# Software-pipelining the expert stage across block and expert boundaries: peeled expert loops, deferred last output step, deferred row accumulation and weight refill

A Trainium2 kernel in raw Bass, reviewed for correctness before it was run.

## The reference

~~~python
import numpy as np
import jax
import jax.numpy as jnp
def _softmax(x, axis=-1):
    return jax.nn.softmax(x, axis=axis)
def _gelu(x):
    return jax.nn.gelu(x, approximate=True)
def _silu(x):
    return jax.nn.silu(x)
def _sigmoid(x):
    return jax.nn.sigmoid(x)
def _layernorm(x, axis=-1, eps=1e-05):
    m = jnp.mean(x, axis=axis, keepdims=True)
    v = jnp.var(x, axis=axis, keepdims=True)
    return (x - m) / jnp.sqrt(v + eps)
def _scatter_add(tgt, idx, src, axis=0):
    return tgt.at[idx].add(src)
def _segment_sum(src, seg, n):
    return jax.ops.segment_sum(src, seg, n)
kernel_name = 'mk_decoder_preln_d1_seqx_r4_f0c4bc'
def setup_inputs(seed: int=0):
    np.random.seed(seed)
    _w = jnp.asarray
    def _rec_inputs():
        import jax
        import jax.numpy as jnp
        _rk = jax.random.key(seed)
        x = -0.000125 + 0.9999 * jax.random.normal(jax.random.fold_in(_rk, 1), (16, 256, 512), jnp.float32)
        _lenS = 256 - jax.random.randint(jax.random.fold_in(_rk, 7), (16,), 0, max(1, 256 // 4) + 1, jnp.int32)
        _lenS2 = 256 - jax.random.randint(jax.random.fold_in(_rk, 8), (16,), 0, max(1, 256 // 4) + 1, jnp.int32)
        _ctx_2048P = jax.random.normal(jax.random.fold_in(_rk, 11), (16, 16, 512), jnp.float32)
        _ctx_2048c = jax.random.dirichlet(jax.random.fold_in(_rk, 511), 0.3 * jnp.ones((16,), jnp.float32), (16, 256))
        _ctx_2048t = jnp.einsum('bsk,bkd->bsd', _ctx_2048c, _ctx_2048P)
        _ctx_2048t = _ctx_2048t * jax.lax.rsqrt(jnp.mean(jnp.square(_ctx_2048t)) + 1e-12) * 0.953939
        ctx_2048 = -1.52775e-05 + 0.999936 * (_ctx_2048t + 0.3 * jax.random.normal(jax.random.fold_in(_rk, 611), (16, 256, 512), jnp.float32))
        return (x, ctx_2048)
    x, ctx_2048 = _rec_inputs()
    def _L0_attn_setup():
        import jax, jax.numpy as jnp
        import numpy as np
        DIM = 512
        N_HEADS = 32
        N_KV_HEADS = 8
        HEAD_DIM = DIM // N_HEADS
        ROPE_BASE = 10000.0
        BATCH = 2
        SEQ = 512
        def _rope_cos_sin(seq_len, dtype=jnp.float32):
            inv_freq = 1.0 / ROPE_BASE ** (jnp.arange(0, HEAD_DIM, 2, dtype=jnp.float32) / HEAD_DIM)
            pos = jnp.arange(seq_len, dtype=jnp.float32)
            freqs = pos[:, None] * inv_freq[None, :]
            return (jnp.cos(freqs).astype(dtype), jnp.sin(freqs).astype(dtype))
        def _apply_rope(x, cos, sin):
            cos = cos[None, None, :, :]
            sin = sin[None, None, :, :]
            x_even = x[..., ::2]
            x_odd = x[..., 1::2]
            rot_even = x_even * cos - x_odd * sin
            rot_odd = x_even * sin + x_odd * cos
            out = jnp.stack((rot_even, rot_odd), axis=-1)
            return out.reshape(x.shape)
        key = jax.random.key(seed)
        ks = jax.random.split(key, 5)
        s = 0.02
        return {'x': jax.random.normal(ks[0], (BATCH, SEQ, DIM), dtype=jnp.float32), 'wq': jax.random.normal(ks[1], (DIM, N_HEADS * HEAD_DIM), dtype=jnp.float32) * s, 'wk': jax.random.normal(ks[2], (DIM, N_KV_HEADS * HEAD_DIM), dtype=jnp.float32) * s, 'wv': jax.random.normal(ks[3], (DIM, N_KV_HEADS * HEAD_DIM), dtype=jnp.float32) * s, 'wo': jax.random.normal(ks[4], (DIM, DIM), dtype=jnp.float32) * s}
    _L0_attn_all = _L0_attn_setup()
    _L0_attn_in = {k: v for k, v in _L0_attn_all.items() if k in ('wq', 'wk', 'wv', 'wo')}
    del _L0_attn_all
    def _L0_xattn_setup():
        import jax, jax.numpy as jnp
        import numpy as np
        B, DIM1, DIM2, LATENT, T = (16, 256, 256, 128, 512)
        LN_EPS = 1e-05
        key = jax.random.key(seed)
        ks = jax.random.split(key, 8)
        def xavier(k, shape):
            fan_out, fan_in = shape
            std = float(np.sqrt(2.0 / (fan_in + fan_out)))
            return jax.random.normal(k, shape, dtype=jnp.float32) * std
        return {'input1': jax.random.normal(ks[0], (B, DIM1, T), dtype=jnp.float32), 'input2': jax.random.normal(ks[1], (B, DIM2, T), dtype=jnp.float32), 'theta_w': xavier(ks[2], (LATENT, DIM2)), 'theta_b': jnp.zeros((LATENT,), jnp.float32), 'phi_w': xavier(ks[3], (LATENT, DIM1)), 'phi_b': jnp.zeros((LATENT,), jnp.float32), 'g_w': xavier(ks[4], (LATENT, DIM1)), 'g_b': jnp.zeros((LATENT,), jnp.float32), 'ln_gamma': jnp.ones((LATENT, T), jnp.float32), 'ln_beta': jnp.zeros((LATENT, T), jnp.float32), 'out_w': xavier(ks[5], (DIM2, LATENT)), 'out_b': jnp.zeros((DIM2,), jnp.float32)}
    _L0_xattn_all = _L0_xattn_setup()
    _L0_xattn_in = {k: v for k, v in _L0_xattn_all.items() if k in ('theta_w', 'theta_b', 'phi_w', 'phi_b', 'g_w', 'g_b', 'ln_gamma', 'ln_beta', 'out_w', 'out_b')}
    del _L0_xattn_all
    def _L0_ffn_setup():
        import jax, jax.numpy as jnp
        import numpy as np
        import math
        D_MODEL = 512
        D_FF = 2048
        NUM_EXPERTS = 8
        TOP_K = 2
        CAPACITY_FACTOR = 1.25
        BATCH, SEQ = (4, 512)
        def _moe_forward(x, Wg, w1, w2):
            B, T, d = x.shape
            S = B * T
            E, K = (NUM_EXPERTS, TOP_K)
            C = math.ceil(CAPACITY_FACTOR * S * K / E)
            xr = x.reshape(S, d)
            probs = jax.nn.softmax(xr @ Wg, axis=-1)
            gate_vals, expert_idx = jax.lax.top_k(probs, K)
            flat_e = expert_idx.reshape(-1)
            oh = jax.nn.one_hot(flat_e, E, dtype=jnp.int32)
            pos = jnp.sum((jnp.cumsum(oh, axis=0) - 1) * oh, axis=1)
            kept = pos < C
            i = jnp.arange(S * K)
            slot = i % K * S + i // K
            sentinel = S * K
            pos_w = jnp.where(kept, pos, C)
            dispatch_mask = jnp.full((E, C), sentinel, dtype=jnp.int32)
            dispatch_mask = dispatch_mask.at[flat_e, pos_w].set(slot.astype(jnp.int32), mode='drop')
            combine_weights = (gate_vals * kept.reshape(S, K)).T
            dispatched = xr[dispatch_mask.reshape(-1) % S].reshape(E, C, d)
            h = jax.nn.relu(jnp.einsum('ecd,edf->ecf', dispatched, w1))
            expert_out = jnp.einsum('ecf,efd->ecd', h, w2)
            rerouted = jnp.zeros((S * K + 1, d), dtype=expert_out.dtype)
            rerouted = rerouted.at[dispatch_mask.reshape(-1)].set(expert_out.reshape(-1, d))
            rerouted = rerouted[:-1].reshape(K, S, d)
            out = jnp.einsum('ks,ksm->sm', combine_weights, rerouted)
            return out.reshape(B, T, d)
        key = jax.random.key(seed)
        k1, k2, k3, k4 = jax.random.split(key, 4)
        x = jax.random.normal(k1, (BATCH, SEQ, D_MODEL), dtype=jnp.float32)
        Wg = jax.random.normal(k2, (D_MODEL, NUM_EXPERTS), dtype=jnp.float32) * 0.02
        w1 = jax.random.normal(k3, (NUM_EXPERTS, D_MODEL, D_FF), dtype=jnp.float32) * 0.02
        w2 = jax.random.normal(k4, (NUM_EXPERTS, D_FF, D_MODEL), dtype=jnp.float32) * 0.02
        return {'x': x, 'Wg': Wg, 'w1': w1, 'w2': w2}
    _L0_ffn_all = _L0_ffn_setup()
    _L0_ffn_in = {k: v for k, v in _L0_ffn_all.items() if k in ('Wg', 'w1', 'w2')}
    del _L0_ffn_all
    return {'x': x, 'ctx_2048': ctx_2048, 'L0_attn_wq': _L0_attn_in['wq'], 'L0_attn_wk': _L0_attn_in['wk'], 'L0_attn_wv': _L0_attn_in['wv'], 'L0_attn_wo': _L0_attn_in['wo'], 'L0_xattn_theta_w': _L0_xattn_in['theta_w'], 'L0_xattn_theta_b': _L0_xattn_in['theta_b'], 'L0_xattn_phi_w': _L0_xattn_in['phi_w'], 'L0_xattn_phi_b': _L0_xattn_in['phi_b'], 'L0_xattn_g_w': _L0_xattn_in['g_w'], 'L0_xattn_g_b': _L0_xattn_in['g_b'], 'L0_xattn_ln_gamma': _L0_xattn_in['ln_gamma'], 'L0_xattn_ln_beta': _L0_xattn_in['ln_beta'], 'L0_xattn_out_w': _L0_xattn_in['out_w'], 'L0_xattn_out_b': _L0_xattn_in['out_b'], 'L0_ffn_Wg': _L0_ffn_in['Wg'], 'L0_ffn_w1': _L0_ffn_in['w1'], 'L0_ffn_w2': _L0_ffn_in['w2']}
def reference(x, ctx_2048, L0_attn_wq, L0_attn_wk, L0_attn_wv, L0_attn_wo, L0_xattn_theta_w, L0_xattn_theta_b, L0_xattn_phi_w, L0_xattn_phi_b, L0_xattn_g_w, L0_xattn_g_b, L0_xattn_ln_gamma, L0_xattn_ln_beta, L0_xattn_out_w, L0_xattn_out_b, L0_ffn_Wg, L0_ffn_w1, L0_ffn_w2):
    import jax
    import jax.numpy as jnp
    def _L0_attn_ref(x, wq, wk, wv, wo):
        import jax, jax.numpy as jnp
        import numpy as np
        DIM = 512
        N_HEADS = 32
        N_KV_HEADS = 8
        HEAD_DIM = DIM // N_HEADS
        ROPE_BASE = 10000.0
        BATCH = 2
        SEQ = 512
        def _rope_cos_sin(seq_len, dtype=jnp.float32):
            inv_freq = 1.0 / ROPE_BASE ** (jnp.arange(0, HEAD_DIM, 2, dtype=jnp.float32) / HEAD_DIM)
            pos = jnp.arange(seq_len, dtype=jnp.float32)
            freqs = pos[:, None] * inv_freq[None, :]
            return (jnp.cos(freqs).astype(dtype), jnp.sin(freqs).astype(dtype))
        def _apply_rope(x, cos, sin):
            cos = cos[None, None, :, :]
            sin = sin[None, None, :, :]
            x_even = x[..., ::2]
            x_odd = x[..., 1::2]
            rot_even = x_even * cos - x_odd * sin
            rot_odd = x_even * sin + x_odd * cos
            out = jnp.stack((rot_even, rot_odd), axis=-1)
            return out.reshape(x.shape)
        b, s, _ = x.shape
        q = (x @ wq).reshape(b, s, N_HEADS, HEAD_DIM).transpose(0, 2, 1, 3)
        k = (x @ wk).reshape(b, s, N_KV_HEADS, HEAD_DIM).transpose(0, 2, 1, 3)
        v = (x @ wv).reshape(b, s, N_KV_HEADS, HEAD_DIM).transpose(0, 2, 1, 3)
        cos, sin = _rope_cos_sin(s, x.dtype)
        q = _apply_rope(q, cos, sin)
        k = _apply_rope(k, cos, sin)
        rep = N_HEADS // N_KV_HEADS
        if rep > 1:
            k = jnp.repeat(k, rep, axis=1)
            v = jnp.repeat(v, rep, axis=1)
        scores = jnp.einsum('bhqd,bhkd->bhqk', q, k) / HEAD_DIM ** 0.5
        causal = jnp.tril(jnp.ones((s, s), dtype=bool))
        scores = jnp.where(causal[None, None], scores, -jnp.inf)
        probs = jax.nn.softmax(scores, axis=-1)
        out = jnp.einsum('bhqk,bhkd->bhqd', probs, v)
        out = out.transpose(0, 2, 1, 3).reshape(b, s, DIM)
        return out @ wo
    def _L0_xattn_ref(input1, input2, theta_w, theta_b, phi_w, phi_b, g_w, g_b, ln_gamma, ln_beta, out_w, out_b):
        import jax, jax.numpy as jnp
        import numpy as np
        B, DIM1, DIM2, LATENT, T = (16, 256, 256, 128, 512)
        LN_EPS = 1e-05
        theta_x = jnp.einsum('ld,bdt->btl', theta_w, input2) + theta_b
        phi_x = jnp.einsum('ld,bdt->blt', phi_w, input1) + phi_b[:, None]
        scores = jnp.einsum('btl,bls->bts', theta_x, phi_x)
        p = jax.nn.softmax(scores, axis=-1)
        g_x = jnp.einsum('ld,bdt->btl', g_w, input1) + g_b
        t_x = jnp.einsum('bts,bsl->blt', p, g_x)
        mu = jnp.mean(t_x, axis=(1, 2), keepdims=True)
        var = jnp.var(t_x, axis=(1, 2), keepdims=True)
        h = (t_x - mu) * jax.lax.rsqrt(var + LN_EPS) * ln_gamma + ln_beta
        h = jax.nn.relu(h)
        w_t = jnp.einsum('ol,blt->bot', out_w, h) + out_b[None, :, None]
        return w_t + input2
    def _L0_ffn_ref(x, Wg, w1, w2):
        import jax, jax.numpy as jnp
        import numpy as np
        import math
        D_MODEL = 512
        D_FF = 2048
        NUM_EXPERTS = 8
        TOP_K = 2
        CAPACITY_FACTOR = 1.25
        BATCH, SEQ = (4, 512)
        def _moe_forward(x, Wg, w1, w2):
            B, T, d = x.shape
            S = B * T
            E, K = (NUM_EXPERTS, TOP_K)
            C = math.ceil(CAPACITY_FACTOR * S * K / E)
            xr = x.reshape(S, d)
            probs = jax.nn.softmax(xr @ Wg, axis=-1)
            gate_vals, expert_idx = jax.lax.top_k(probs, K)
            flat_e = expert_idx.reshape(-1)
            oh = jax.nn.one_hot(flat_e, E, dtype=jnp.int32)
            pos = jnp.sum((jnp.cumsum(oh, axis=0) - 1) * oh, axis=1)
            kept = pos < C
            i = jnp.arange(S * K)
            slot = i % K * S + i // K
            sentinel = S * K
            pos_w = jnp.where(kept, pos, C)
            dispatch_mask = jnp.full((E, C), sentinel, dtype=jnp.int32)
            dispatch_mask = dispatch_mask.at[flat_e, pos_w].set(slot.astype(jnp.int32), mode='drop')
            combine_weights = (gate_vals * kept.reshape(S, K)).T
            dispatched = xr[dispatch_mask.reshape(-1) % S].reshape(E, C, d)
            h = jax.nn.relu(jnp.einsum('ecd,edf->ecf', dispatched, w1))
            expert_out = jnp.einsum('ecf,efd->ecd', h, w2)
            rerouted = jnp.zeros((S * K + 1, d), dtype=expert_out.dtype)
            rerouted = rerouted.at[dispatch_mask.reshape(-1)].set(expert_out.reshape(-1, d))
            rerouted = rerouted[:-1].reshape(K, S, d)
            out = jnp.einsum('ks,ksm->sm', combine_weights, rerouted)
            return out.reshape(B, T, d)
        return _moe_forward(x, Wg, w1, w2)
    x = x + _L0_attn_ref(_layernorm(x, axis=-1), L0_attn_wq, L0_attn_wk, L0_attn_wv, L0_attn_wo)
    x = x + _L0_xattn_ref(_layernorm(x, axis=-1), ctx_2048, L0_xattn_theta_w, L0_xattn_theta_b, L0_xattn_phi_w, L0_xattn_phi_b, L0_xattn_g_w, L0_xattn_g_b, L0_xattn_ln_gamma, L0_xattn_ln_beta, L0_xattn_out_w, L0_xattn_out_b)
    x = x + _L0_ffn_ref(_layernorm(x, axis=-1), L0_ffn_Wg, L0_ffn_w1, L0_ffn_w2)
    return x
_drawn_inputs = setup_inputs
def setup_inputs(seed=0):
    import zlib
    import numpy as np
    out = dict(_drawn_inputs(seed))
    spreads = {'L0_xattn_theta_b': (0.0, 0.1),
     'L0_xattn_phi_b': (0.0, 0.8),
     'L0_xattn_g_b': (0.0, 0.1),
     'L0_xattn_ln_gamma': (1.0, 0.2),
     'L0_xattn_ln_beta': (0.0, 0.1),
     'L0_xattn_out_b': (0.0, 0.1)}
    factors = {'L0_attn_wq': 5.563, 'L0_attn_wk': 5.5}
    for name, (base, spread) in spreads.items():
        noise = np.random.default_rng([zlib.crc32(name.encode()), seed]).standard_normal(out[name].shape)
        drawn = base * np.exp(spread * noise) if base else spread * noise
        out[name] = jnp.asarray(drawn.astype(out[name].dtype))
    for name, factor in factors.items():
        out[name] = (out[name] * factor).astype(out[name].dtype)
    return out
~~~

## The kernel before

This version passed the check below.

Parts that the change does not touch are left out, as marked.

~~~python
from contextlib import ExitStack
import concourse.bass as bass
from concourse import mybir
F32 = mybir.dt.float32
F32R = mybir.dt.float32r
BF16 = mybir.dt.bfloat16
I32 = mybir.dt.int32
ALU = mybir.AluOpType
ACT = mybir.ActivationFunctionType
AX = mybir.AxisListType
P = 128
B, S, D = 16, 256, 512
NT = B * S // P
TPB = S // P
KD = D // P
H, G, HD = 32, 8, 16
REP = H // G
KVW = G * HD
QKV = D + 2 * KVW
VW = HD + 8
LAT = 128
E, FF, TOPK = 8, 2048, 2
CAP = (5 * B * S * TOPK) // (4 * E)
NF = FF // P
SLOTS = E * CAP
BLK = CAP // 2
BT = BLK // P
ST = SLOTS // P
EPS = 1e-5
MASKED = -1e30
ONE = 1
CH = 4
def wait(eng, sem, value):
    if not (isinstance(value, int) and value <= 0):
        eng.wait_ge(sem, ONE + value)
def wait_apart(eng, sem, value, passed, start=ONE):
    if not (isinstance(value, int) and value <= 0):
        eng.wait_ge(sem, start + value).then_inc(passed, 1)
def f32(ap):
    return ap.bitcast(F32)
class Scope:
# ... lines 42 to 53 left out
    def sb(self, name, shape, dt=F32):
        return self.ctx.enter_context(self.nc.sbuf_tensor(name, shape, dt))
    def ps(self, name, shape, dt=F32):
        return self.ctx.enter_context(self.nc.psum_tensor(name, shape, dt))
    def sem(self, name):
        self.sems.append(self.nc.alloc_semaphore(name))
        return self.sems[-1]
    def zero_sem(self, name):
        self.zero_sems.append(self.nc.alloc_semaphore(name))
        return self.zero_sems[-1]
    def credit(self):
# ... lines 65 to 67 left out
        self.nc.all_engine_barrier()
def split_passes(eng, out, lhs, rhs, first=True, last=True, **kw):
    eng.matmul(out, lhs[0], rhs[0], start=first, stop=False, **kw)
    eng.matmul(out, lhs[0], rhs[1], start=False, stop=False, **kw)
    return eng.matmul(out, lhs[1], rhs[0], start=False, stop=last, **kw)
def stage_constants(nc, io, t):
    with Scope(nc) as s:
# ... lines 75 to 119 left out
        def _(dve):
            dve.wait_ge(raw_loaded, ONE + 16 * len(names))
            for i, n in enumerate(names):
                dve.wait_ge(hi_done, ONE + i + 1)
                dve.tensor_tensor(t[n][1][:], raw[n][:], f32(t[n][0][:]), ALU.subtract).then_inc(lo_done, 1)
def stage_qkv(nc, io, t):
    with Scope(nc) as s:
# ... lines 127 to 146 left out
        steps = NT // CH
        def turns(eng, first, turn):
            first()
            turn(0, True, True)
# ... lines 151 to 188 left out
        def _(act):
            def split_hi(n, c):
                act.wait_ge(xT_ready, ONE + n + 1)
                wait(act, proj_ready, n - CH + 1)
# ... lines 193 to 207 left out
        def _(dve):
# ... lines 209 to 214 left out
            def normalise(j, c):
# ... lines 216 to 218 left out
                dve.tensor_scalar(xn[:, c, :], x[:, c, :], mv[:, c, 0:1], rstd[:, c:c + 1],
                                  ALU.subtract, ALU.mult).then_inc(xn_ready, 1)
            def split_lo(n, c):
                dve.wait_ge(xh_ready, ONE + n + 1)
                dve.tensor_tensor(xl[c][:].rearrange("p k n -> p (k n)"), xT[c % 2][:],
                                  f32(xh[c][:]).rearrange("p k n -> p (k n)"), ALU.subtract).then_inc(xl_ready, 1)
            def first():
                dve.memset(t["v"][:], 1.0).then_inc(v_done, 1)
# ... lines 227 to 284 left out
def stage_attention(nc, t):
    with Scope(nc) as s:
        R = 2
# ... lines 288 to 308 left out
        def _(pool):
            with pool.Fori(0, B) as b:
                for g in range(G):
# ... lines 312 to 317 left out
                    for u in range(TPB):
# ... lines 319 to 327 left out
                        pool.tensor_tensor(qs[:, :, :, 1, :], q4, f32(qs[:, :, :, 0, :]),
                                           ALU.subtract).then_inc(sm["stack_ready"], 1)
                        wait_apart(pool, sm["q_hi"], 4 * n + 2 * u + 2, passed_pool)
                        pool.tensor_tensor(ks[:, :, 1, :, :], k4, f32(ks[:, :, 0, :, :]),
                                           ALU.subtract).then_inc(sm["stack_ready"], 1)
        def slots(eng, slot, first):
            first()
            slot(0, 0, True, True, False)
# ... lines 336 to 489 left out
def stage_out_proj(nc, io, t):
    with Scope(nc) as s:
# ... lines 492 to 506 left out
        steps = NT // CH
        def turns(eng, first, turn):
            first()
            turn(0, True)
# ... lines 511 to 546 left out
        def _(act):
            def split_hi(n, c):
                act.wait_ge(sm["turned"], ONE + n + 1)
                wait(act, sm["y_ready"], n - CH + 1)
# ... lines 551 to 560 left out
        def _(dve):
            def split_lo(n, c):
                dve.wait_ge(sm["hi"], ONE + n + 1)
                dve.tensor_tensor(al[c][:].rearrange("p k n -> p (k n)"), aT[c][:],
                                  f32(ah[c][:]).rearrange("p k n -> p (k n)"), ALU.subtract).then_inc(sm["lo"], 1)
            def first():
                for c in range(CH):
# ... lines 568 to 605 left out
def stage_cross(nc, io, t):
    CB = 2
    NTT = D // P
    SCORE_BANK = (3, 0, 1, 2)
    with Scope(nc) as s:
# ... lines 611 to 650 left out
        bias_of = {"theta": "theta_b", "phi": "phi_b", "g": None}
        def turns(eng, front, middle, tail):
            front(0)
            with eng.Fori(0, steps - 1) as j:
# ... lines 655 to 681 left out
        def _(pool):
            def front(j):
                for c in chains:
                    n = CB * j + c
                    wait_apart(pool, sm["ctx_hi"], n + 1, sm["passed_pool"])
                    pool.tensor_tensor(R1[c][:, 2:4, :], ctx_in[c][:], f32(R1[c][:, 0:2, :]),
                                       ALU.subtract).then_inc(sm["ctx_lo"], 1)
            def middle(j):
                for c in chains:
# ... lines 691 to 714 left out
        def _(act):
# ... lines 716 to 755 left out
            def tail(j, ahead):
# ... lines 757 to 766 left out
                for c in chains:
                    n = CB * j + c
                    act.wait_ge(sm["scaled"], ONE + n + 1)
                    act.activation(R3[c][:, 0, :], prob[c][:, 2, :], ACT.Relu).then_inc(sm["h_hi"], 1)
                if ahead:
                    latent_hi(j + 1, "g")
# ... lines 773 to 785 left out
        def _(dve):
            def norm_input(j, c):
                n = CB * j + c
                for u in range(TPB):
                    dve.tensor_scalar(xin[c][:, u, :], t["act"][:, TPB * n + u, :],
                                      t["mean1"][:, TPB * n + u, :], t["rstd1"][:, TPB * n + u, :],
                                      ALU.subtract, ALU.mult).then_inc(sm["xin"], 1)
            def xin_lo(j, c):
                n = CB * j + c
# ... lines 795 to 797 left out
            def latent_lo(j, name):
                r2, at, bias = r2_of[name], bank_of[name], bias_of[name]
                for c in chains:
# ... lines 801 to 806 left out
                    else:
                        dve.tensor_tensor(R2[c][:, r2 + 1, :], bank[c][at][:], f32(R2[c][:, r2, :]),
                                          ALU.subtract).then_inc(sm[name + "_lo"], 1)
            def front(j):
                for c in chains:
# ... lines 812 to 816 left out
            def middle(j):
                def maximum(c, i):
                    n = CB * j + c
                    dve.wait_ge(sm["scores"], ONE + NTT * n + i + 1)
                    dve.tensor_reduce(mx[:, c, i:i + 1], bank[c][SCORE_BANK[i]][:], AX.X, ALU.max)\
                        .then_inc(sm["max"], 1)
                    dve.wait_ge(sm["max"], ONE + NTT * n + i + 1)
                    dve.tensor_scalar(nmx[:, c, i:i + 1], mx[:, c, i:i + 1], -1.0, None, ALU.mult)\
                        .then_inc(sm["neg_max"], 1)
# ... lines 826 to 845 left out
            def tail(j, ahead):
# ... lines 847 to 873 left out
                for c in chains:
                    n = CB * j + c
                    dve.scalar_tensor_tensor(prob[c][:, 1, :], prob[c][:, 0, :], gmv[:, c, 0:1], t["gamma"][:],
                                             ALU.subtract, ALU.mult).then_inc(sm["centred"], 1)
                for c in chains:
                    n = CB * j + c
# ... lines 880 to 885 left out
                for c in chains:
                    n = CB * j + c
                    dve.wait_ge(sm["h_hi"], ONE + n + 1)
                    dve.scalar_tensor_tensor(R3[c][:, 1, :], prob[c][:, 2, :], 0.0, f32(R3[c][:, 0, :]),
                                             ALU.max, ALU.subtract).then_inc(sm["h_lo"], 1)
                if ahead:
                    latent_lo(j + 1, "g")
# ... lines 893 to 907 left out
                for c in chains:
                    n = CB * j + c
                    dve.wait_ge(sm["rstd"], ONE + n + 1)
                    for u in range(TPB):
                        dve.tensor_scalar(prob[c][:, u, :], res[c][:, u, :], mv[:, c, u, 0:1], rstd[:, c, u:u + 1],
                                          ALU.subtract, ALU.mult).then_inc(sm["xn3"], 1)
                if ahead:
                    latent_lo(j + 1, "theta")
                for c in chains:
                    n = CB * j + c
                    for u in range(TPB):
                        dve.wait_ge(sm["x3_hi"], ONE + TPB * n + u + 1)
                        dve.tensor_tensor(R3[c][:, 2 + u, :], bank[c][u][:], f32(R3[c][:, u, :]),
                                          ALU.subtract).then_inc(sm["x3_lo"], 1)
                for c in chains:
                    n = CB * j + c
# ... lines 924 to 929 left out
        def _(pe):
# ... lines 931 to 939 left out
            def phi(j):
                for c in chains:
                    n = CB * j + c
                    pe.wait_ge(sm["xin_lo"], ONE + n + 1)
                    for k in range(TPB):
                        m = split_passes(pe, bank[c][3][:], [w[:, k, :] for w in t["phi_w"]],
                                         (R1[c][:, 4 + k, :], R1[c][:, 6 + k, :]), k == 0, k == TPB - 1)
                    m.then_inc(sm["phi"], 1)
            def g(j):
                for c in chains:
                    n = CB * j + c
                    for i in range(NTT):
                        for k in range(TPB):
                            m = split_passes(pe, bank[c][2][:, i * P:(i + 1) * P],
                                             (R1[c][:, 4 + k, i * P:(i + 1) * P], R1[c][:, 6 + k, i * P:(i + 1) * P]),
                                             [w[:, k, :] for w in t["g_w"]], k == 0, k == TPB - 1)
# ... lines 956 to 960 left out
            def middle(j):
                for c in chains:
# ... lines 963 to 965 left out
                    for i in range(NTT):
                        if i == 1:
                            wait(pe, sm["lgT_kept"], n + 1 - CB)
                            wait(pe, sm["logits_kept"], n + 1 - CB)
                        m = split_passes(pe, bank[c][SCORE_BANK[i]][:],
                                         (R2[c][:, 0, i * P:(i + 1) * P], R2[c][:, 1, i * P:(i + 1) * P]),
                                         (R2[c][:, 2, :], R2[c][:, 3, :]))
# ... lines 973 to 981 left out
                for c in chains:
                    n = CB * j + c
                    for i in range(NTT):
                        pe.wait_ge(sm["pT_lo"], ONE + NTT * n + i + 1)
                        m = split_passes(pe, bank[c][0][:],
                                         (R2[c][:, 4, i * P:(i + 1) * P], R2[c][:, 5, i * P:(i + 1) * P]),
                                         (R1[c][:, i, :], R1[c][:, NTT + i, :]), i == 0, i == NTT - 1)
                    m.then_inc(sm["tx"], 1)
            def tail(j, ahead):
                for c in chains:
                    n = CB * j + c
                    pe.wait_ge(sm["row_m2"], ONE + n + 1)
                    pe.matmul(bank[c][1][:, 0:2], t["avg"][:], pmv[:, c, :], start=True, stop=True)\
                        .then_inc(sm["all_moments"], 1)
                if ahead:
                    phi(j + 1)
                    g(j + 1)
                for c in chains:
                    n = CB * j + c
                    pe.wait_ge(sm["h_lo"], ONE + n + 1)
                    for u in range(TPB):
                        split_passes(pe, bank[c][u][:], [w[:, u * P:(u + 1) * P] for w in t["out_w"]],
                                     (R3[c][:, 0, :], R3[c][:, 1, :])).then_inc(sm["out"], 1)
                if ahead:
# ... lines 1006 to 1014 left out
                for c in chains:
                    n = CB * j + c
                    pe.wait_ge(sm["x3_lo"], ONE + TPB * (n + 1))
                    for k in range(KD):
                        m = split_passes(pe, bank[c][0][0:E, 0:TPB * P].rearrange("e (u n) -> e u n", u=TPB),
                                         [w[:, k, :] for w in t["router_w"]],
                                         [R3[c][:, q:q + TPB, k * P:(k + 1) * P] for q in (0, 2)], k == 0, k == KD - 1)
# ... lines 1022 to 1029 left out
def stage_route(nc, io, t):
    with Scope(nc) as s:
        W = [P, NT, E]
# ... lines 1033 to 1078 left out
        def _(dve):
# ... lines 1080 to 1084 left out
            def tiles(ap):
                return ap.unsqueeze(2).to_broadcast(W)
            def experts(ap):
                return ap.unsqueeze(1).to_broadcast(W)
            TT, TS, RED = dve.tensor_tensor, dve.tensor_scalar, dve.tensor_reduce
            link(RED(red[:, 0, :], lg[:], AX.X, ALU.max))
            TT(ex[:], lg[:], tiles(red[:, 0, :]), ALU.subtract).then_inc(sm["exp_in"], 1)
            dve.wait_ge(sm["iota"], ONE + 1 + TOPK)
            dve.tensor_copy(ef[:], ei[:])
            link(dve.tensor_copy(tokenf[:], t["choice"][:, 0, :, 0]))
            TS(em[:], ef[:], float(-E), None, ALU.add)
            TS(ec[:], ef[:], float(CAP), None, ALU.mult)
            dve.wait_ge(sm["exp"], ONE + 1)
            link(RED(red[:, 1, :], ex[:], AX.X, ALU.add))
            link(dve.reciprocal(red[:, 2, :], red[:, 1, :]))
            link(TT(prob[:], ex[:], tiles(red[:, 2, :]), ALU.mult))
            for k in range(TOPK):
                link(RED(gate[:, k, :], prob[:], AX.X, ALU.max))
                link(TT(eq[:], prob[:], tiles(gate[:, k, :]), ALU.is_equal))
                link(TT(eq[:], eq[:], experts(em[:]), ALU.mult))
                link(RED(red[:, 3, :], eq[:], AX.X, ALU.min))
                link(TT(hot[k][:], tiles(red[:, 3, :]), experts(em[:]), ALU.is_equal))
                if k == 0:
                    link(dve.scalar_tensor_tensor(prob[:], hot[k][:], -2.0, prob[:], ALU.mult, ALU.add))
# ... lines 1109 to 1114 left out
            while step < NT:
                TT(scan[1 - a][:, step:, :], scan[a][:, step:, :], scan[a][:, :NT - step, :], ALU.add)
                link(dve.tensor_copy(scan[1 - a][:, :step, :], scan[a][:, :step, :]))
                step, a = 2 * step, 1 - a
            link(TT(place[:], scan[a][:], total[:], ALU.subtract))
            link(TT(place[:], place[:], pp[:, 0:NT * E].rearrange("p (a e) -> p a e", e=E), ALU.add))
            TS(kept[:], place[:], float(CAP), None, ALU.is_lt)
            link(TT(place[:], place[:], experts(ec[:]), ALU.add))
            link(TT(place[:], place[:], kept[:], ALU.mult))
            for k in range(TOPK):
# ... lines 1125 to 1127 left out
                link(RED(slot[:], tmp[:], AX.X, ALU.add))
                link(TS(dump[:], tokenf[:], float(SLOTS + k * B * S), None, ALU.add))
                dve.tensor_copy(t["choice"][:, k, :, 1].bitcast(F32), gate[:, k, :])
                link(TS(has[:], has[:], -1.0, 1.0, ALU.mult, ALU.add))
# ... lines 1132 to 1135 left out
        def _(pe):
            pe.wait_ge(sm["counts"], ONE + 1)
            c = chosen[:].rearrange("p a e -> p (a e)")
            pe.matmul(pp[:, 0:NT * E], t["upper"][:], c, start=True, stop=True)
            pe.matmul(pp[:, NT * E:2 * NT * E], t["ones"][:], c, start=True, stop=True).then_inc(sm["counts"], 1)
def stage_experts(nc, io, t):
    with Scope(nc) as s:
        RW = 2
        HB = BLK // 2
        w1 = [s.sb(f"ex_w1_{p}", [P, NF, KD, P], F32R) for p in "hl"]
        w2 = [s.sb(f"ex_w2_{p}", [P, NF, D], F32R) for p in "hl"]
        raw = s.sb("ex_raw", [P, RW, 2, D])
        xT = [[s.sb(f"ex_xT{b}{p}", [P, KD, BLK], F32R) for p in "hl"] for b in range(2)]
        h = [[s.sb(f"ex_h{r}{p}", [P, 2, HB], F32R) for p in "hl"] for r in range(2)]
        xg = [s.sb(f"ex_xg{r}", [P, D]) for r in range(2)]
        gi = [s.sb(f"ex_gi{r}", [P, 1], I32) for r in range(2)]
        ys = s.sb("ex_ys", [P, BT, D])
        rows_in = s.sb("ex_rows_in", [P, BT], I32)
        rows_out = s.sb("ex_rows_out", [P, BT], I32)
        slot_gather = s.sb("ex_slot_gather", [P, ST + BT + 2], I32)
        slot_scatter = s.sb("ex_slot_scatter", [P, ST], I32)
        slot_gate = s.sb("ex_slot_gate", [P, ST])
        filled = s.sb("ex_filled", [P, ST])
        tab = ys[0:ST, 0, 0:2 * P].bitcast(I32)
        tabf = ys[0:ST, 1, 0:2 * P].rearrange("a (o b) -> a o b", o=2)
        hid = s.ps("ex_hid", [P, 2, 512])
        acc = [s.ps(f"ex_acc{i}", [P, D]) for i in range(BT)]
        xb = s.ps("ex_xb", [P, D])
        raw_loaded = [s.sem(f"raw_loaded{r}") for r in range(RW)]
        gathered = [s.zero_sem(f"gathered{r}") for r in range(2)]
        choices_out, rows_loaded, rows_stored = (
            s.zero_sem("ex_" + n) for n in ("choices_out", "rows_loaded", "rows_stored"))
        names = ("table_loaded", "table_f", "table_T", "padded", "filled", "slots_ready", "w_hi", "w_lo", "idx_col",
                 "row_cols", "x_turned", "x_hi", "x_lo", "hidden", "h_hi", "h_lo", "used", "rows_done",
                 "passed_pool", "passed_dve")
        sm = {n: s.sem("ex_" + n) for n in names}
        s.credit()
        block = s.ctx.enter_context(nc.Block())
        TURN = {3 * i: i for i in range(BT)}
        @block.sync
        def _(sp):
            def load(e, f):
                wait(sp, sm["w_lo"], 2 * (NF * e + f - RW) + 2 if f >= RW else 2 * NF * e)
                sp.dma_start(raw[:, f % RW, 0, :], io["w1_tiles"][NF * e + f]).then_inc(raw_loaded[f % RW], 16)
                sp.dma_start(raw[:, f % RW, 1, :], io["w2_tiles"][NF * e + f]).then_inc(raw_loaded[f % RW], 16)
            for f in range(NF):
                load(0, f)
            sp.wait_ge(choices_out, 16 * TOPK * NT)
            sp.dma_start(tab, io["table"][0:SLOTS, :].rearrange("(a b) o -> a (b o)", b=P))\
                .then_inc(sm["table_loaded"], 16)
            with sp.Fori(1, E) as e:
                for f in range(NF):
                    load(e, f)
        @block.gpsimd
        def _(pool):
            def gather(n, r, first):
                if not first:
                    wait_apart(pool, sm["x_turned"], n - 1, sm["passed_pool"])
                pool.tensor_copy(gi[r][:], slot_gather[:, bass.ds(n, 1)]).then_inc(sm["idx_col"], 1)
                wait_apart(pool, sm["idx_col"], n + 1, sm["passed_pool"])
                pool.indirect_dma_start(xg[r][:], None, io["xn3"][:, :], bass.IndirectOffsetOnAxis(gi[r][:], 0))\
                    .then_inc(gathered[r], 16)
            for k in range(TOPK):
                for n in range(NT):
                    pool.indirect_dma_start(io["table"][:, :],
                                            bass.IndirectOffsetOnAxis(t["choice_slot"][:, k, n:n + 1], 0),
                                            t["choice"][:, k, n, :], None).then_inc(choices_out, 16)
            pool.wait_ge(sm["slots_ready"], ONE + 1)
            gather(0, 0, True)
            gather(1, 1, True)
            for i in range(2, BT + 2):
                gather(i, i % 2, False)
            with pool.Fori(0, E) as e:
                for b in range(2):
                    m = 2 * e + b
                    pool.tensor_copy(rows_in[:], slot_gather[:, bass.ds(BT * m, BT)]).then_inc(sm["row_cols"], 1)
                    pool.tensor_copy(rows_out[:], slot_scatter[:, bass.ds(BT * m, BT)]).then_inc(sm["row_cols"], 1)
                    wait_apart(pool, sm["row_cols"], 2 * m + 2, sm["passed_pool"])
                    for i in range(BT):
                        pool.indirect_dma_start(ys[:, i, :], None, io["out_rows"][:, :],
                                                bass.IndirectOffsetOnAxis(rows_in[:, i:i + 1], 0))\
                            .then_inc(rows_loaded, 16)
                    for i in range(BT):
                        gather(BT * (m + 1) + 2 + i, (BT * (1 - b) + i) % 2, False)
                    for i in range(BT):
                        wait_apart(pool, sm["rows_done"], BT * (m + 1) + i + 1, sm["passed_pool"])
                        pool.indirect_dma_start(io["out_rows"][:, :],
                                                bass.IndirectOffsetOnAxis(rows_out[:, i:i + 1], 0), ys[:, i, :], None,
                                                bounds_check=B * S - 1, oob_is_err=False).then_inc(rows_stored, 16)
                    wait_apart(pool, rows_stored, 16 * BT * (m + 1), sm["passed_pool"], start=0)
            for r in range(2):
                pool.wait_ge(gathered[r], 16 * ((ST + BT + 2 + 1 - r) // 2))
        @block.scalar
        def _(act):
            def turn_hi(m, b, i):
                act.wait_ge(sm["x_turned"], ONE + BT * m + i + 1)
                act.activation(xT[b][0][:, :, i * P:(i + 1) * P], xb[:].rearrange("p (k n) -> p k n", k=KD), ACT.Copy)\
                    .then_inc(sm["x_hi"], 1)
            def split_hi(e, f):
                act.wait_ge(raw_loaded[f % RW], ONE + (32 * ((NF * e + f - f % RW) // RW + 1) if isinstance(e, int) else
                            e * (32 * NF // RW) + 32 * (f // RW + 1)))
                wait(act, sm["used"], 2 * NF * e - NF + f + 1 if not isinstance(e, int) or e else 0)
                act.activation(w1[0][:, f, :, :].rearrange("p k n -> p (k n)"), raw[:, f % RW, 0, :], ACT.Copy)\
                    .then_inc(sm["w_hi"], 1)
                act.activation(w2[0][:, f, :], raw[:, f % RW, 1, :], ACT.Copy).then_inc(sm["w_hi"], 1)
            def block_steps(e, b, refill):
                m = 2 * e + b
                for f in range(NF):
                    act.wait_ge(sm["hidden"], ONE + NF * m + f + 1)
                    act.activation(h[f % 2][0][:], hid[:, :, 0:HB], ACT.Relu).then_inc(sm["h_hi"], 1)
                    if f in TURN:
                        turn_hi(m + 1, 1 - b, TURN[f])
                    if refill and f >= 2:
                        split_hi(e + 1, f - 2)
                if refill:
                    split_hi(e + 1, NF - 2)
                    split_hi(e + 1, NF - 1)
            for f in range(NF):
                split_hi(0, f)
            for i in range(BT):
                turn_hi(0, 0, i)
            with act.Fori(0, E - 1) as e:
                block_steps(e, 0, False)
                block_steps(e, 1, True)
            block_steps(E - 1, 0, False)
            block_steps(E - 1, 1, False)
        @block.vector
        def _(dve):
            def turn_lo(m, b, i):
                dve.wait_ge(sm["x_hi"], ONE + BT * m + i + 1)
                dve.tensor_tensor(xT[b][1][:, :, i * P:(i + 1) * P], xb[:].rearrange("p (k n) -> p k n", k=KD),
                                  f32(xT[b][0][:, :, i * P:(i + 1) * P]), ALU.subtract).then_inc(sm["x_lo"], 1)
            def split_lo(e, f):
                dve.wait_ge(sm["w_hi"], ONE + 2 * (NF * e + f + 1))
                dve.tensor_tensor(w1[1][:, f, :, :].rearrange("p k n -> p (k n)"), raw[:, f % RW, 0, :],
                                  f32(w1[0][:, f, :, :]).rearrange("p k n -> p (k n)"), ALU.subtract)\
                    .then_inc(sm["w_lo"], 1)
                dve.tensor_tensor(w2[1][:, f, :], raw[:, f % RW, 1, :], f32(w2[0][:, f, :]), ALU.subtract)\
                    .then_inc(sm["w_lo"], 1)
            def block_steps(e, b, refill):
                m = 2 * e + b
                for f in range(NF):
                    dve.wait_ge(sm["h_hi"], ONE + NF * m + f + 1)
                    dve.scalar_tensor_tensor(h[f % 2][1][:], hid[:, :, 0:HB], 0.0, f32(h[f % 2][0][:]),
                                             ALU.max, ALU.subtract).then_inc(sm["h_lo"], 1)
                    if f in TURN:
                        turn_lo(m + 1, 1 - b, TURN[f])
                    if refill and f >= 2:
                        split_lo(e + 1, f - 2)
                wait_apart(dve, rows_loaded, 16 * BT * (m + 1), sm["passed_dve"], start=0)
                wait_apart(dve, sm["used"], NF * (m + 1), sm["passed_dve"])
                for i in range(BT):
                    dve.scalar_tensor_tensor(ys[:, i, :], acc[i][:], slot_gate[:, bass.ds(BT * m + i, 1)], ys[:, i, :],
                                             ALU.mult, ALU.add).then_inc(sm["rows_done"], 1)
                if refill:
                    split_lo(e + 1, NF - 2)
                    split_lo(e + 1, NF - 1)
            for f in range(NF):
                split_lo(0, f)
            dve.memset(slot_gather[:], 0).then_inc(sm["padded"], 1)
            dve.wait_ge(sm["table_loaded"], ONE + 16)
            pairs = tab.rearrange("a (b o) -> a b o", o=2)
            dve.tensor_copy(tabf[:, 0, :], pairs[:, :, 0]).then_inc(sm["table_f"], 1)
            dve.tensor_copy(tabf[:, 1, :], pairs[:, :, 1].bitcast(F32)).then_inc(sm["table_f"], 1)
            dve.wait_ge(sm["table_T"], ONE + 1)
            dve.tensor_scalar(filled[:], xb[:, 0:ST], float(B * S), None, ALU.is_lt).then_inc(sm["filled"], 1)
            dve.tensor_copy(slot_scatter[:], xb[:, 0:ST])
            dve.tensor_copy(slot_gate[:], xb[:, ST:2 * ST]).then_inc(sm["rows_done"], BT)
            dve.wait_ge(sm["padded"], ONE + 1)
            dve.wait_ge(sm["filled"], ONE + 1)
            dve.tensor_tensor(slot_gather[:, 0:ST], xb[:, 0:ST], filled[:], ALU.mult).then_inc(sm["slots_ready"], 1)
            dve.wait_ge(sm["slots_ready"], ONE + 1)
            for i in range(BT):
                turn_lo(0, 0, i)
            with dve.Fori(0, E - 1) as e:
                block_steps(e, 0, False)
                block_steps(e, 1, True)
            block_steps(E - 1, 0, False)
            block_steps(E - 1, 1, False)
        @block.tensor
        def _(pe):
            def turn(m, i, parity, first):
                n = BT * m + i
                r = (parity * BT + i) % 2
                pe.wait_ge(gathered[r], 16 * (BT * m // 2 + i // 2 + 1) if isinstance(m, int) else
                           first * (16 * BT) + 16 * ((parity * BT + i) // 2 + 1))
                wait(pe, sm["x_lo"], n)
                for k in range(KD):
                    q = pe.transpose(xb[:, k * P:(k + 1) * P], xg[r][:, k * P:(k + 1) * P], t["ident"][:])
                q.then_inc(sm["x_turned"], 1)
            pe.wait_ge(sm["table_f"], ONE + 2)
            for o in range(2):
                q = pe.transpose(xb[:, o * ST:(o + 1) * ST], tabf[:, o, :], t["ident"][0:ST, 0:ST])
            q.then_inc(sm["table_T"], 1)
            pe.wait_ge(sm["slots_ready"], ONE + 1)
            for i in range(BT):
                turn(0, i, 0, 0)
            with pe.Fori(0, E) as e:
                for b in range(2):
                    m = 2 * e + b
                    def outputs(f):
                        pe.wait_ge(sm["h_lo"], ONE + NF * m + f + 1)
                        for i in range(BT):
                            if f == 0:
                                pe.wait_ge(sm["rows_done"], ONE + BT * m + i + 1)
                            hh, hl = (x[:].rearrange("p a n -> p (a n)")[:, i * P:(i + 1) * P] for x in h[f % 2])
                            q = split_passes(pe, acc[i][:], (hh, hl), [w[:, f, :] for w in w2], f == 0, f == NF - 1)
                        q.then_inc(sm["used"], 1)
                    pe.wait_ge(sm["x_lo"], ONE + BT * (m + 1))
                    for f in range(NF):
                        pe.wait_ge(sm["w_lo"], ONE + 2 * (NF * e + f + 1))
                        pe.wait_ge(sm["h_lo"], ONE + NF * m + f)
                        for k in range(KD):
                            for a, q in ((0, 0), (0, 1), (1, 0)):
                                for z in range(2):
                                    i = pe.matmul(hid[:, z, 0:HB], w1[a][:, f, k, :],
                                                  xT[b][q][:, k, z * HB:(z + 1) * HB], start=k == 0 and a + q == 0,
                                                  stop=k == KD - 1 and a == 1)
                        i.then_inc(sm["hidden"], 1)
                        if f in TURN:
                            turn(m + 1, TURN[f], 1 - b, e + b)
                        if f:
                            outputs(f - 1)
                    outputs(NF - 1)
def decoder_layer(nc, io):
    with Scope(nc) as s:
        t = {}
        t["ident"] = s.sb("ident", [P, P])
        t["identb"] = s.sb("identb", [P, P], BF16)
        t["mask"] = s.sb("mask", [P, P], BF16)
        t["ones"] = s.sb("ones", [P, P])
        t["upper"] = s.sb("upper", [P, P])
        t["avg"] = s.sb("avg", [P, P])
        t["half"] = s.sb("half", [P, 1])
        t["eps"] = s.sb("eps", [P, 1])
        t["choice"] = s.sb("choice", [P, TOPK, NT, 2], I32)
        t["choice_slot"] = s.sb("choice_slot", [P, TOPK, NT], I32)
        with Scope(nc) as a:
            t["logits"] = a.sb("logits", [P, NT, E])
            t["act"] = a.sb("act", [P, NT, D])
            t["mean1"] = a.sb("mean1", [P, NT, 1])
            t["rstd1"] = a.sb("rstd1", [P, NT, 1])
            for n in ("theta_b", "phi_b", "g_b"):
                t[n] = a.sb(n + "_col", [P, 1])
            t["out_b"] = a.sb("out_b_col", [P, TPB])
            t["gamma"] = a.sb("gamma", [P, D])
            t["beta"] = a.sb("beta", [P, D])
            shapes = {"theta_w": [P, TPB, LAT], "phi_w": [P, TPB, LAT], "g_w": [P, TPB, LAT],
                      "out_w": [P, S], "router_w": [P, KD, E]}
            for n, shape in shapes.items():
                t[n] = [a.sb(f"{n}_{p}", shape, F32R) for p in ("hi", "lo")]
            with Scope(nc) as o:
                t["wo"] = [o.sb(f"wo_{p}", [P, KD, D], F32R) for p in ("hi", "lo")]
                with Scope(nc) as q:
                    t["k"] = q.sb("k", [P, NT, KVW])
                    t["v"] = q.sb("v", [P, NT, G, VW])
                    t["cos"] = q.sb("cos", [P, TPB, HD])
                    t["sin"] = q.sb("sin", [P, TPB, HD])
                    with Scope(nc) as w:
                        t["wqkv"] = [w.sb(f"wqkv_{p}", [P, KD, QKV], F32R) for p in ("hi", "lo")]
                        t["split"] = ["wqkv", "wo", *shapes]
# ... lines 1397 to 1403 left out
def build(nc, arrays, out):
    io = {}
    for name, (shape, dt) in arrays.items():
        io[name] = nc.dram_tensor(f"in_{name}_dram", shape, dt, kind="ExternalInput").ap()
    xn3 = nc.dram_tensor("xn3_dram", [B * S, D], F32, kind="Internal").ap()
    io["table"] = nc.dram_tensor("slot_table_dram", [SLOTS + TOPK * B * S, 2], I32, kind="Internal").ap()
# ... lines 1410 to 1416 left out
def kernel(x, ctx_2048, L0_attn_wq, L0_attn_wk, L0_attn_wv, L0_attn_wo, L0_xattn_theta_w, L0_xattn_theta_b,
           L0_xattn_phi_w, L0_xattn_phi_b, L0_xattn_g_w, L0_xattn_g_b, L0_xattn_ln_gamma, L0_xattn_ln_beta,
           L0_xattn_out_w, L0_xattn_out_b, L0_ffn_Wg, L0_ffn_w1, L0_ffn_w2):
    import numpy as np
    import concourse.bacc as bacc
    from concourse.bass_utils import run_bass_kernel_spmd
    order = np.concatenate([np.arange(0, HD, 2), np.arange(1, HD, 2)])
    def halves(w):
        w = np.asarray(w)
        return w.reshape(D, -1, HD)[:, :, order].reshape(D, -1)
    def contraction_tiles(w):
        w = np.asarray(w)
        return np.ascontiguousarray(w.reshape(-1, P, w.shape[1]).transpose(1, 0, 2))
    inv_freq = (1.0 / 10000.0 ** (np.arange(0, HD, 2, dtype=np.float32) / HD)).astype(np.float32)
    angle = np.arange(S, dtype=np.float32)[:, None] * inv_freq[None, :]
    cos, sin = np.cos(angle).astype(np.float32), np.sin(angle).astype(np.float32)
    def position_tiles(a):
        return np.ascontiguousarray(a.reshape(TPB, P, HD).transpose(1, 0, 2))
    arrays = {
        "x": np.ascontiguousarray(x),
# ... lines 1437 to 1455 left out
    }
    nc = bacc.Bacc("TRN2", target_bir_lowering=False, num_devices=1)
    out = nc.dram_tensor("out_dram", [B, S, D], F32, kind="ExternalOutput").ap()
    build(nc, {n: (a.shape, mybir.dt.from_np(a.dtype)) for n, a in arrays.items()}, out)
    r = run_bass_kernel_spmd(nc, [{f"in_{n}_dram": a for n, a in arrays.items()}], core_ids=[0])
    return r.results[0]["out_dram"]
~~~

## The change

The change removes the bubble at the end of every block of slots in the expert stage. The last output product of a block is issued after the first hidden product of the next block, so TensorE has work while ScalarE and VectorE finish that next block's first hidden chunk. The scaled add into the residual rows moves into the first step of the following block, and the last two weight chunks of an expert are split during the first two steps of its own first block. To express this, TensorE, ScalarE and VectorE all run expert 0 and the last expert outside a loop over experts 1 to 6, and one helper, `refilled`, states which chunk is split at which step.

~~~diff
--- before.py
+++ after.py
@@ -1171,8 +1171,19 @@
         sm = {n: s.sem("ex_" + n) for n in names}
         s.credit()
         block = s.ctx.enter_context(nc.Block())
         TURN = {3 * i: i for i in range(BT)}
+        def refilled(e, b, f):
+            if b == 1 and f >= 2 and not (isinstance(e, int) and e == E - 1):
+                return e + 1, f - 2
+            if b == 0 and f < 2 and not (isinstance(e, int) and e == 0):
+                return e, NF - 2 + f
+            return None
+        def experts(eng, expert):
+            expert(0)
+            with eng.Fori(1, E - 1) as e:
+                expert(e)
+            expert(E - 1)
         @block.sync
         def _(sp):
             def load(e, f):
                 wait(sp, sm["w_lo"], 2 * (NF * e + f - RW) + 2 if f >= RW else 2 * NF * e)
@@ -1237,29 +1248,23 @@
                 wait(act, sm["used"], 2 * NF * e - NF + f + 1 if not isinstance(e, int) or e else 0)
                 act.activation(w1[0][:, f, :, :].rearrange("p k n -> p (k n)"), raw[:, f % RW, 0, :], ACT.Copy)\
                     .then_inc(sm["w_hi"], 1)
                 act.activation(w2[0][:, f, :], raw[:, f % RW, 1, :], ACT.Copy).then_inc(sm["w_hi"], 1)
-            def block_steps(e, b, refill):
-                m = 2 * e + b
-                for f in range(NF):
-                    act.wait_ge(sm["hidden"], ONE + NF * m + f + 1)
-                    act.activation(h[f % 2][0][:], hid[:, :, 0:HB], ACT.Relu).then_inc(sm["h_hi"], 1)
-                    if f in TURN:
-                        turn_hi(m + 1, 1 - b, TURN[f])
-                    if refill and f >= 2:
-                        split_hi(e + 1, f - 2)
-                if refill:
-                    split_hi(e + 1, NF - 2)
-                    split_hi(e + 1, NF - 1)
+            def expert(e):
+                for b in range(2):
+                    m = 2 * e + b
+                    for f in range(NF):
+                        act.wait_ge(sm["hidden"], ONE + NF * m + f + 1)
+                        act.activation(h[f % 2][0][:], hid[:, :, 0:HB], ACT.Relu).then_inc(sm["h_hi"], 1)
+                        if f in TURN:
+                            turn_hi(m + 1, 1 - b, TURN[f])
+                        if refilled(e, b, f):
+                            split_hi(*refilled(e, b, f))
             for f in range(NF):
                 split_hi(0, f)
             for i in range(BT):
                 turn_hi(0, 0, i)
-            with act.Fori(0, E - 1) as e:
-                block_steps(e, 0, False)
-                block_steps(e, 1, True)
-            block_steps(E - 1, 0, False)
-            block_steps(E - 1, 1, False)
+            experts(act, expert)
         @block.vector
         def _(dve):
             def turn_lo(m, b, i):
                 dve.wait_ge(sm["x_hi"], ONE + BT * m + i + 1)
@@ -1271,26 +1276,27 @@
                                   f32(w1[0][:, f, :, :]).rearrange("p k n -> p (k n)"), ALU.subtract)\
                     .then_inc(sm["w_lo"], 1)
                 dve.tensor_tensor(w2[1][:, f, :], raw[:, f % RW, 1, :], f32(w2[0][:, f, :]), ALU.subtract)\
                     .then_inc(sm["w_lo"], 1)
-            def block_steps(e, b, refill):
-                m = 2 * e + b
-                for f in range(NF):
-                    dve.wait_ge(sm["h_hi"], ONE + NF * m + f + 1)
-                    dve.scalar_tensor_tensor(h[f % 2][1][:], hid[:, :, 0:HB], 0.0, f32(h[f % 2][0][:]),
-                                             ALU.max, ALU.subtract).then_inc(sm["h_lo"], 1)
-                    if f in TURN:
-                        turn_lo(m + 1, 1 - b, TURN[f])
-                    if refill and f >= 2:
-                        split_lo(e + 1, f - 2)
+            def add_rows(m):
                 wait_apart(dve, rows_loaded, 16 * BT * (m + 1), sm["passed_dve"], start=0)
                 wait_apart(dve, sm["used"], NF * (m + 1), sm["passed_dve"])
                 for i in range(BT):
                     dve.scalar_tensor_tensor(ys[:, i, :], acc[i][:], slot_gate[:, bass.ds(BT * m + i, 1)], ys[:, i, :],
                                              ALU.mult, ALU.add).then_inc(sm["rows_done"], 1)
-                if refill:
-                    split_lo(e + 1, NF - 2)
-                    split_lo(e + 1, NF - 1)
+            def expert(e):
+                for b in range(2):
+                    m = 2 * e + b
+                    for f in range(NF):
+                        dve.wait_ge(sm["h_hi"], ONE + NF * m + f + 1)
+                        dve.scalar_tensor_tensor(h[f % 2][1][:], hid[:, :, 0:HB], 0.0, f32(h[f % 2][0][:]),
+                                                 ALU.max, ALU.subtract).then_inc(sm["h_lo"], 1)
+                        if f == 0 and not (isinstance(m, int) and m == 0):
+                            add_rows(m - 1)
+                        if f in TURN:
+                            turn_lo(m + 1, 1 - b, TURN[f])
+                        if refilled(e, b, f):
+                            split_lo(*refilled(e, b, f))
             for f in range(NF):
                 split_lo(0, f)
             dve.memset(slot_gather[:], 0).then_inc(sm["padded"], 1)
             dve.wait_ge(sm["table_loaded"], ONE + 16)
@@ -1306,19 +1312,16 @@
             dve.tensor_tensor(slot_gather[:, 0:ST], xb[:, 0:ST], filled[:], ALU.mult).then_inc(sm["slots_ready"], 1)
             dve.wait_ge(sm["slots_ready"], ONE + 1)
             for i in range(BT):
                 turn_lo(0, 0, i)
-            with dve.Fori(0, E - 1) as e:
-                block_steps(e, 0, False)
-                block_steps(e, 1, True)
-            block_steps(E - 1, 0, False)
-            block_steps(E - 1, 1, False)
+            experts(dve, expert)
+            add_rows(2 * E - 1)
         @block.tensor
         def _(pe):
             def turn(m, i, parity, first):
                 n = BT * m + i
                 r = (parity * BT + i) % 2
-                pe.wait_ge(gathered[r], 16 * (BT * m // 2 + i // 2 + 1) if isinstance(m, int) else
+                pe.wait_ge(gathered[r], 16 * (n // 2 + 1) if isinstance(n, int) else
                            first * (16 * BT) + 16 * ((parity * BT + i) // 2 + 1))
                 wait(pe, sm["x_lo"], n)
                 for k in range(KD):
                     q = pe.transpose(xb[:, k * P:(k + 1) * P], xg[r][:, k * P:(k + 1) * P], t["ident"][:])
@@ -1329,19 +1332,19 @@
             q.then_inc(sm["table_T"], 1)
             pe.wait_ge(sm["slots_ready"], ONE + 1)
             for i in range(BT):
                 turn(0, i, 0, 0)
-            with pe.Fori(0, E) as e:
+            def outputs(m, f):
+                pe.wait_ge(sm["h_lo"], ONE + NF * m + f + 1)
+                for i in range(BT):
+                    if f == 0:
+                        pe.wait_ge(sm["rows_done"], ONE + BT * m + i + 1)
+                    hh, hl = (x[:].rearrange("p a n -> p (a n)")[:, i * P:(i + 1) * P] for x in h[f % 2])
+                    q = split_passes(pe, acc[i][:], (hh, hl), [w[:, f, :] for w in w2], f == 0, f == NF - 1)
+                q.then_inc(sm["used"], 1)
+            def expert(e):
                 for b in range(2):
                     m = 2 * e + b
-                    def outputs(f):
-                        pe.wait_ge(sm["h_lo"], ONE + NF * m + f + 1)
-                        for i in range(BT):
-                            if f == 0:
-                                pe.wait_ge(sm["rows_done"], ONE + BT * m + i + 1)
-                            hh, hl = (x[:].rearrange("p a n -> p (a n)")[:, i * P:(i + 1) * P] for x in h[f % 2])
-                            q = split_passes(pe, acc[i][:], (hh, hl), [w[:, f, :] for w in w2], f == 0, f == NF - 1)
-                        q.then_inc(sm["used"], 1)
                     pe.wait_ge(sm["x_lo"], ONE + BT * (m + 1))
                     for f in range(NF):
                         pe.wait_ge(sm["w_lo"], ONE + 2 * (NF * e + f + 1))
                         pe.wait_ge(sm["h_lo"], ONE + NF * m + f)
@@ -1354,10 +1357,13 @@
                         i.then_inc(sm["hidden"], 1)
                         if f in TURN:
                             turn(m + 1, TURN[f], 1 - b, e + b)
                         if f:
-                            outputs(f - 1)
-                    outputs(NF - 1)
+                            outputs(m, f - 1)
+                        elif not (isinstance(m, int) and m == 0):
+                            outputs(m - 1, NF - 1)
+            experts(pe, expert)
+            outputs(2 * E - 1, NF - 1)
 def decoder_layer(nc, io):
     with Scope(nc) as s:
         t = {}
         t["ident"] = s.sb("ident", [P, P])
~~~

## The check

The check is the build for the chip, then a run in the instruction-level simulator with its race detector on. The run must end, and the outputs must be finite and agree with the reference within bounds. The ways it can end:

A. it passes
B. a data race: two accesses to the same memory (SBUF, PSUM or DRAM) that nothing orders, a PSUM bank conflict among them
C. a semaphore race: a wait that different increments can meet, or an increment or clear that is not ordered with a wait and can change what the wait sees
D. deadlock or hang: instructions wait on each other for ever, whether the build finds the cycle, the simulator stops, or the run times out
E. NaN or inf turns up in an output or on the way
F. wrong values: finite, but they differ from the reference by more than the check allows
G. a read of memory that was never written or still holds another tile's data, or an access out of bounds
H. the build refuses the kernel: no space, an operand or instruction that the hardware rules do not allow, or a check of the builder such as low-precision accumulation
I. the chip stops the program with an error

## The review, before the run

The numbers used are BT=5, NF=16, E=8, blocks m=0..15, ST=80.

**`h` reuse, the riskiest place.** `outputs(m - 1, NF - 1)` now reads `h[1]` after hidden(m,0). ScalarE next writes `h[1]` at (m,1), after `act.wait_ge(sm["hidden"], ONE + NF * m + f + 1)` with f=1. TensorE issues hidden(m,1) after that output step, so the write is ordered. At (m,0) ScalarE writes `h[0]`, last read by outputs(m-1,14), which precedes hidden(m,0). NF is even, so parity holds across blocks.

**`hid`.** hidden(m,0) waits for h_lo at ONE+16m, which means both readers of the last chunk are done.

**Weights.** outputs(2e-1,15) reads the previous expert's `w2[:, 15]` inside expert e. The refill of (e,15) waits for `used` at 2·16e-16+15+1 = 32e, which is exactly that step's increment. Chunk 14 waits for 32e-1, issued before hidden(2e,0).

Chunk 15 is split at (2e,1), when TensorE has already passed the output step, so there is no cycle. Hidden(2e,14) and hidden(2e,15) wait on w_lo for these chunks. Split order stays 0..13, 14, 15, so the w_hi and w_lo counts stay monotone.

**`refilled`.** Expert 0 refills nothing in b=0. Experts 0..6 give (e+1, 0..13) in b=1, and experts 1..7 give (e, 14..15) in b=0. Expert 7 gives None in b=1. Every chunk of experts 1..7 appears once. The integer branch of the `raw_loaded` wait gives 32·(8e+f//2+1), equal to the symbolic form.

**Raw loads.** load(e+1,0) waits for w_lo at 32(e+1), now met at (e,0,1). Its first consumer is at (e,1,2).

**`acc` and `rows_done`.** `add_rows(m - 1)` waits for `used` at 16m, which is outputs(m-1,15). outputs(m,0), issued at f=1, waits for 5m+i+1. The initial credit of BT plus add_rows(0..m-1) supplies it. VectorE reaches add_rows after h_lo(m,0), so hidden(m,1) can proceed. `used` totals 16·16=256 with the trailing `outputs(2 * E - 1, NF - 1)`; `rows_done` totals 5+80=85, the last value Pool waits for.

**Deadlock.** TensorE at (m,0) runs hidden, turn(m+1,0), then outputs(m-1,15). The turn needs gather 5m+5, issued in Pool iteration m-1 with i=3, ahead of that iteration's scatter waits. Apart from earlier turns, iteration m-1 needs only add_rows(m-2), done at (m-1,0), to reach that gather. Turn(m+1,2) at f=6 needs gather 5m+7 from Pool iteration m, after add_rows(m-1) at (m,0). No edge points backwards. Pool's last gather, 86, waits for 85 turns, and 85 are issued.

**`ys` and `rows_loaded`.** Loads for block m follow `rows_stored` of m-1, which follows add_rows(m-1). The later add therefore cannot see the next block's rows or mix its DMA increments with them.

**`xb`, `xT`.** The x_lo waits are unchanged. xT[1-b] was last read by hidden(m-1,15), before turn(m+1,0).

**Gather count.** `16 * (n // 2 + 1)` now serves integer m+1 = 1, 2, 15 and 16. Buffer r = n%2. In the symbolic form n = 5(2(e+b)+1-b)+i, so n//2 = 5(e+b)+(5(1-b)+i)//2, which matches.

**PSUM.** There are five `acc` banks, two `hid` banks and one `xb` bank. VectorE reading one `acc` bank overlaps TensorE only on `hid` or on another `acc` bank. Interleaved accumulation groups lie in different banks, so no start flag clears another's bits.

**Numerics.** The products, their order within each accumulation and the row order are unchanged.

**Least trusted.** `slot_gate[:, bass.ds(BT * m + i, 1)]` is now called with m-1, giving 10e-5+i in the b=0 case. With e≥1 the index is at least 5 and within 80 columns. Only a builder that ignored the loop's lower bound would refuse it.

Chances: A 88, B 3, C 2, D 2, E 0.5, F 1, G 1, H 2, I 0.5.

Forecast: A.

## The result

The version passed the check.

## Which parts matter

Each of these was run through the same check:

- the change without its part at lines 1241 to 1261 (from `def block_steps(e, b, refill):`) of the kernel before: passed the check
- the change without its part at lines 1333 to 1359 (from `with pe.Fori(0, E) as e:`) of the kernel before: passed the check

## Why

The version passed, so the points below explain a result that held, except where a variant is marked as not run. The counts use BT=5, NF=16, E=8 and blocks m=0..15.

**Chunk buffer `h[1]`.** `outputs(m - 1, NF - 1)` reads `h[1]` during step 0 of block m. ScalarE next writes `h[1]` at step 1, after `act.wait_ge(sm["hidden"], ONE + NF * m + f + 1)` with f=1. TensorE issues hidden(m,1) after the deferred output, so the write comes after the read. Had the output moved to after hidden(m,1), that wait would no longer cover the read, and `h[1]` could be overwritten. Not run.

**`acc` and the residual rows.** `add_rows(m - 1)` waits for `used` at 16m, the count that outputs(m-1,15) completes. The next group starts in outputs(m,0), which for each i waits for `rows_done` at ONE+5m+i+1. The initial credit of 5 and the adds of blocks 0..m-1 supply that. Each `acc` tile fills one bank, so VectorE may still read `acc[1]` while TensorE restarts `acc[0]`.

The add must stay early. VectorE runs it at `if f == 0`, and TensorE waits for it in outputs(m,0), placed after hidden(m,1) and before hidden(m,2). If VectorE ran the add after its step 2, it would first need hidden(m,2), which in code order stands behind TensorE's wait for that add. That would be a cycle. Not run.

**Weight refill.** The reader of the last chunk of `w2` is now inside the next expert. ScalarE overwrites chunk 15 only once `used` reaches 2·16e−16+15+1 = 32e, the count of that very output. `refilled` names each chunk of experts 1..7 once, in order 0..13, 14, 15, so the totals on `w_hi` and `w_lo` keep their meaning.

**Gather counts.** Peeling makes m an integer in the first and last experts, so the turns now see m = 1, 2, 15 and 16. The old integer branch, `16 * (BT * m // 2 + i // 2 + 1)`, saw only m=0. For m=1, i=1 the row is n=6 in buffer 0, whose gathers are 0, 2, 4 and 6: four DMAs, 64. The old formula gives 48, the new `16 * (n // 2 + 1)` gives 64. Kept as it was, the transpose could have read `xg` before its gather landed. Not run.

**What the left-out parts show.** Without the ScalarE part, ScalarE splits chunks 14 and 15 at the end of the previous expert. Its wait for `used` at 32(e+1) is met by the output that TensorE issues after hidden(2e+2,0). That hidden product needs `h_lo` of the old block, `x_lo` and chunk 0 of the weights, and the transpose that follows it needs `x_lo` and its gather; none of these depends on the two late splits. No cycle arises, and this passed.

Without the TensorE part, the last output of each block comes earlier, so `used` merely arrives sooner. This passed too. In these two mixes the running totals still meet every wait. That does not hold for every mix. With only the VectorE part left out, VectorE would wait at the end of expert e for ScalarE's split of chunk 15, which now stands behind hidden(2e+2,1), and that product waits for the `h_lo` that VectorE issues only afterwards: a cycle. Not run.

**Not settled.** No run leaves out the VectorE part or the new integer branch in `turn`. Nothing shown measures whether the bubble shrank.

## On a chip

The pass shows no race among the modelled accesses, but no run on a chip is shown, and neither is any timing. The Trainium skill's PSUM page says that two engines in the same bank and quadrant at once raise an error at run time; by the code, VectorE's reads of `acc` and TensorE's writes are kept apart by `used` and `rows_done`, and this rests on that code and the simulator only.

## The review in hindsight

The forecast was right. The deciding steps were the `h[1]` order through `hidden`, the match of 32e between the refill wait and the deferred output, and the edge by edge walk through TensorE, VectorE and Pool.

Two points could be sharper. "Chunk 15 is split at (2e,1), when TensorE has already passed the output step, so there is no cycle" gives a sufficient reason, not a needed one: with the ScalarE part left out, that split sits at the end of the previous expert and the run still passed. The gather count was checked as correct, but the review did not say that the old integer formula falls 16 short at m=1, i=1, which by the code, though no run shows it, makes that line a necessary part of the peeling.

The place named as least trusted, `slot_gate` indexed with m-1, was accepted by the builder.

## What to carry to other kernels

When work is deferred across a loop boundary, find the next writer of each buffer the deferred step reads, and check that it waits, directly or through another engine's wait (as VectorE does here through ScalarE), for that step's own completion, or for a later completion on an engine that finishes its work in order, as TensorE does with matmuls. Where waits use running totals, as here, one engine's schedule can sometimes shift without the others, and two such mixes passed the check; walk each mix for cycles, since by the code the one that leaves out only the VectorE part would deadlock. When peeling turns a symbolic index into an integer, evaluate each wait formula again at the new integers. Before accepting a deferred PSUM evacuation, check that the next accumulation into that bank waits for it, since the skill's PSUM page requires engines on one bank and quadrant to be kept apart.
